# A change to a kernel

A Trainium2 kernel in Tile. Each change is traced through the code before it is run; then its result is given, and at the end why.

## The inputs

From the reference program:

~~~python
kernel_name = 'mk_adj_resnorm_d4_adj_64_5ce835'
~~~

The reference program's inputs, by name, type and shape:

~~~text
x: float32 [3327, 64]
adj: float32 [3327, 3327]
L0_gnn_t: float32 [1]
L1_gnn_att_W: float32 [128, 1]
L1_gnn_att_b: float32 [1]
L2_gnn_W: float32 [2, 128, 64]
L3_gnn_weight: float32 [64, 64]
L3_gnn_bias: float32 [64]
~~~

## The kernel

This version passes the check below. Parts that the changes do not touch are left out, as marked.

~~~python
from contextlib import ExitStack
import numpy as np
import concourse.bass as bass
import concourse.tile as tile
from concourse import mybir
from concourse.masks import make_identity
from concourse._compat import with_exitstack
F32 = mybir.dt.float32
BF16 = mybir.dt.bfloat16
I16 = mybir.dt.int16
I32 = mybir.dt.int32
AF = mybir.ActivationFunctionType
# ... lines 13 to 16 left out
N = 3327
NB = 26
NP = NB * P
D = 64
CW = 416
HALF = NP // 2
NBH = NB // 2
def slot(jb):
    return 2 * (jb % NBH) + jb // NBH
CPH = HALF // CW
QW = NP // 4
CPQ = QW // CW
EARLY = 4
LATE = 3
# ... lines 31 to 33 left out
FIRST_T = 8
BATCH_T = 2
# ... lines 36 to 70 left out
):
# ... lines 72 to 75 left out
    early = ctx.enter_context(tc.tile_pool(name="early", bufs=1))
    dram = ctx.enter_context(tc.tile_pool(name="dram", bufs=1, space=bass.MemoryType.DRAM))
    x0 = xpool.tile([P, NB, D], F32, tag="x", name="x0")
    for h, queue in enumerate((nc.sync, nc.scalar)):
        queue.dma_start(
            x0[:, h::2, :], x_in[h * HALF : (h + 1) * HALF].rearrange("(c p) d -> p c d", p=P)
# ... lines 82 to 108 left out
    kept = {}
    for jb in range(NB - 1, NB - EARLY - 1, -1):
        kept[jb] = early.tile([P, NP], F32, name=f"kept_{jb}")
    def keep(blocks):
        for jb in blocks:
            nc.sync.dma_start(kept[jb], adjT[jb * P : (jb + 1) * P, :])
    keep((NB - 1, NB - 2))
# ... lines 116 to 123 left out
    with nc.allow_non_contiguous_dma(reason="two short columns"):
        for h in range(2):
            rows = slice(h * D, (h + 1) * D)
# ... lines 127 to 151 left out
    for h in range(2):
        rows = slice(h * D, (h + 1) * D)
# ... lines 154 to 161 left out
    for h in range(2):
        rows, last = slice(h * D, (h + 1) * D), slice((h + 1) * D - 1, (h + 1) * D)
        nc.vector.tensor_scalar(all_m[rows, last], ident[rows, last], -1.0, None, ALU.add)
# ... lines 165 to 168 left out
    def block(pool, jb, **kw):
        at = pool.tile([P, NP], F32, **kw)
        nc.sync.dma_start(at, adjT[jb * P : (jb + 1) * P, :])
        return at
    fours = [(g, min(4, NBH - g)) for g in range(0, NBH, 4)]
    threes = [(g, min(3, NBH - g)) for g in range(0, NBH, 3)]
# ... lines 175 to 209 left out
            pt = ps.tile([P, 4 * P], F32, tag="pt", name=f"pt_{name}_{g}")
            for c in range(n):
                nc.tensor.transpose(pt[:width, c * P : (c + 1) * P], src[:, slot(g + c), :], ident)
            copy = nc.vector.tensor_copy if (g // 4) % 2 else nc.scalar.copy
            copy(dst[:width, g * P : (g + n) * P], pt[:width, : n * P])
    def by_half(v):
        return v.rearrange("p (n h) d -> p n h d", h=2)
    def stack_columns(ps, src, dst, name):
        pairs = by_half(src)
        for g in range(0, NBH, 4):
            n = min(4, NBH - g)
            pt = ps.tile([P, 4 * P], F32, tag="pt", name=f"pt_{name}_{g}")
            for c in range(n):
                nc.tensor.transpose(
                    pt[:, c * P : (c + 1) * P],
                    pairs[:, g + c].rearrange("p h d -> p (h d)"),
                    ident,
                )
            copy = nc.vector.tensor_copy if (g // 4) % 2 else nc.scalar.copy
            copy(dst[:, g * P : (g + n) * P], pt[:, : n * P])
    def to_rows(ps, src, width, name):
        per = 512 // width
        for g, n in ((0, 7), (7, 6), (13, 7), (20, 6)):
            pt = ps.tile([P, per, width], F32, tag="pr", name=f"pr_{name}_{g}")
            for c in range(n):
                nc.tensor.transpose(
                    pt[:, c, :], src[:width, (g + c) * P : (g + c + 1) * P], ident[:width, :width]
                )
            yield g, n, pt[:, :n, :]
    def layer_3_constants():
        nc.gpsimd.tensor_scalar(w3_dg, w3_dg, float(2**27), None, ALU.mult)
    def centred_weights(ps):
        pw = ps.tile([P, P], F32, name="pw_3")
        nc.tensor.matmul(pw, center, w3_dg, start=True, stop=True)
        nc.scalar.copy(w3_dg, pw)
    @with_exitstack
    def layers(ctx, x2, x3, begun_here, kept, ready, ahead_ctx, strm):
        cols = x2.rearrange("p n d -> p (n d)")
        carry = ctx.enter_context(tc.tile_pool(name="carry", bufs=1, reuse_waits="tile"))
        upto = carry.tile([P, 64], BF16, name="upto")
        nc.gpsimd.memset(upto[:, :32], 1.0)
        nc.gpsimd.memset(upto[:, 32:], 0.0)
        tb = carry.tile([P, 2, CW], BF16, name="tb")
        over = carry.tile([P, NP], BF16, name="over")
        t_rows = dram.tile([NB + 1, NP], BF16, name="t_rows")
        more_ctx = ExitStack()
        tm = more_ctx.enter_context(
            tc.tile_pool(name="tmask", bufs=1, reuse_waits="tile")
        ).tile([P, NP], BF16, name="tm")
        more = more_ctx.enter_context(tc.tile_pool(name="more", bufs=MORE, reuse_waits="tile"))
        in_order = ctx.enter_context(ExitStack())
# ... lines 261 to 267 stand in the diff
            if to_load:
                q = to_load.pop(0)
                h, jb = steps[q]
                ahead[q] = l3w.tile([P, HALF], F32, tag="ah", bufs=LOADS, name=f"ah_{h}_{jb}")
# ... lines 272 to 288 stand in the diff
        def masks(q):
# ... lines 290 to 296 stand in the diff
            Q = 32
            to = dst.rearrange("p (n k) -> p n k", k=P)
            for h in range(2):
                for f in range(D // Q):
                    rows = slice(h * D + f * Q, h * D + (f + 1) * Q)
                    for q in range(P // Q):
                        nodes = slice(q * Q, (q + 1) * Q)
                        nc.vector.transpose(
                            out=to[rows, :, nodes],
                            in_=by_half(src)[nodes, :, h, f * Q : (f + 1) * Q],
                        )
        def to_stack(ps, src, dst, g, n, copy, name):
            pt = ps.tile([P, 4 * P], F32, tag="pt", name=f"pt_{name}_{g}")
            for c in range(n):
                nc.tensor.transpose(
                    pt[:, c * P : (c + 1) * P],
                    by_half(src)[:, g + c].rearrange("p h d -> p (h d)"), ident,
                )
            copy(dst[:, g * P : (g + n) * P], pt[:, : n * P])
        def node_products(ps, hT, w, g, n, name):
            pt = ps.tile([P, 4, 2, D], F32, tag="pn", name=f"pn_{name}_{g}")
            for c in range(n):
                nc.tensor.matmul(
                    pt[:, c].rearrange("p h d -> p (h d)"),
                    hT[:, (g + c) * P : (g + c + 1) * P], w, start=True, stop=True,
                )
            return pt[:, :n]
        x2T = x3.rearrange("p n d -> p (n d)")
        hT = x2T
        l3c = ctx.enter_context(
            tc.tile_pool(name="l3c", bufs=1, space=PSUM, side="right", reuse_waits="tile")
        )
        banks = [l3c.tile([P, 2, 512], F32, name=f"cnt_{c}") for c in range(2)]
        cnt = [b[:, :, :CW] for b in banks]
        acc = [cnt[1 - c % 2][:, c // 2, :] for c in range(CPH)]
        pinned = ctx.enter_context(ExitStack())
        pinned.enter_context(
            tc.manual_schedule(engines={mybir.EngineType.DVE, mybir.EngineType.Activation})
# ... lines 335 to 341 stand in the diff
        def t_masks(jb):
            t_done.add(jb)
            for h, of in enumerate(halves_of(blocks[jb])):
                m = t_at.pop(0)
                t_at.append(m)
                nc.vector.tensor_scalar(m, of, 0.0, None, ALU.not_equal)
                t_made.append((jb, h, m))
        def t_counts():
            while t_made:
                jb, h, m = t_made.pop(0)
                for c in range(CPH):
                    nc.tensor.matmul(
                        t_ps[h][c * 32 : (c + 1) * 32, :], upto[:, 31 - jb : 63 - jb],
                        m[:, c * CW : (c + 1) * CW], start=(h, c) not in t_begun,
                        stop=len(t_done) == NB, skip_group_check=True,
                    )
                    t_begun.add((h, c))
        def t_out():
            for h in range(2):
                nc.vector.tensor_scalar(tb[:, h], t_ps[h], CLAMP, None, ALU.min)
            for c in range(CPH):
                nc.gpsimd.dma_start(
                    by_chunk(t_rows)[c], tb[c * 32 : c * 32 + NB + 1]
                )
        def first_masks():
            firsts = by_chunk(adjT.rearrange("(b p) i -> p b i", p=P)[0])
            m0 = l3m.tile([P, HALF], BF16, tag="mask", name="m0").bitcast(F32)
            m0 = m0.rearrange("p (h k) -> p h k", h=2)
            nc.gpsimd.memset(m0, 0.0)
            for c in range(CPH):
                nc.gpsimd.dma_start(m0[c * 32 : c * 32 + NB], firsts[c])
            return m0
        def first_weights(m0):
            nc.vector.tensor_scalar(m0, m0, 0.0, (NEIGH + 1) * STEP, ALU.not_equal, ALU.mult)
            nc.vector.scalar_tensor_tensor(m0, tb, -STEP, m0, op0=ALU.mult, op1=ALU.add)
            nc.vector.tensor_scalar(tb.bitcast(I16), m0, 0.0, None, ALU.max)
        with tc.tile_pool(
            name="l2p", bufs=2 if begun_here else 1, space=PSUM, reuse_waits="tile"
        ) as l2p:
            t_ps += [
                l2p.tile([P, 512], F32, bufs=1, tag=f"t{h}", name=f"t_{h}")[:, :CW]
                for h in range(2)
            ]
            for k in range(2):
                hw = lj
                nxt = cols
                begun = set()
                def turned(i):
                    to_stack(l2p, x2, hT, *groups[i], nc.scalar.copy, "x2")
                groups = fours if k else threes
                def top(i, copy=nc.vector.tensor_copy):
                    g, n = groups[i]
                    pn = node_products(l2p, hT, w2_dg[:, 2 * k, :], g, n, f"l2_{k}")
                    copy(by_half(hw)[:, g : g + n], pn)
                def bottom(c):
                    nc.tensor.matmul(
                        acc[c], w2_dg[:, 2 * k + 1, :], hT[:, c * CW : (c + 1) * CW],
                        start=c not in begun, stop=False, skip_group_check=True,
                    )
                    begun.add(c)
                def add(c, jb, last=False):
                    for h in range(2):
                        o = h * HALF + c * CW
                        nc.tensor.matmul(
                            acc[c][h * D : (h + 1) * D, :], hw[:, slot(jb), :],
                            blocks[jb][:, o : o + CW], start=c not in begun, stop=last,
                            skip_group_check=True,
                        )
                    begun.add(c)
                soon = [jb for jb in kept if jb >= NB - EARLY]
                others = [jb for jb in range(NB) if jb not in kept and jb not in ready]
# ... lines 413 to 429 stand in the diff
                    stay, end = stay[:-2], stay[-2:]
                    share = -(-len(others) // len(stay))
                    for i, jb in enumerate(stay):
                        order += [jb] + others[i * share : (i + 1) * share]
                blocks = {**ready, **kept}
                if k == 0 and not begun_here:
                    turned(0)
                    turned(1)
                    top(0, nc.scalar.copy)
                    turned(2)
                    top(1)
                    for c in range(CPH):
                        add(c, order[0])
                    turned(3)
                    top(2)
                    turned(4)
                    top(3)
                    for c in range(CPH):
                        add(c, order[1])
                    top(4)
                    for c in range(CPH):
                        bottom(c)
                    warm_t = small.tile([P, 1], F32, tag="warm", name="warm_t")
                    nc.scalar.activation(warm_t, ones, AF.Tanh)
                    order = order[2:]
                elif k == 0:
                    turned_by_squares(x2, hT)
                elif k:
                    top(0)
                    bottom(0)
                    bottom(1)
                    top(1)
                    bottom(2)
                    for c in range(CPH - 1):
                        add(c, order[0])
                    top(2)
                    bottom(CPH - 1)
                    add(CPH - 1, order[0])
                    top(3)
                seen, held = {}, {}
                for i, jb in enumerate(order):
                    if jb not in blocks:
                        if len(seen) % (UNDER_WAY + MORE) < MORE :
                            blocks[jb] = held[jb] = block(more, jb, tag="bt", name=f"bt_l2_{k}_{jb}")
                        else:
                            blocks[jb] = block(strm, jb, tag="at", name=f"at_l2_{k}_{jb}")
                        seen[jb] = blocks[jb]
# ... lines 477 to 485 stand in the diff
                            both_masks(b, at)
                    if k == 0 and begun_here:
                        if i == 8:
                            for c in range(CPH):
# ... lines 490 to 499 stand in the diff
                    nc.scalar.activation(nxt[:, c * CW : (c + 1) * CW], acc[c], AF.Tanh)
# ... lines 501 to 515 stand in the diff
        def count(c, q):
            for e in range(2):
                of = slice((2 * c + e) * CW, (2 * c + e + 1) * CW)
                nc.tensor.matmul(
                    cnt[c][:, e, :], tri, mask[q][:, of], start=True, stop=True,
                    skip_group_check=True,
                )
        def read(c, q, vector):
            if q >= len(steps):
                return
            h, jb = steps[q]
            w = l3w.tile(
                [P, 2, CW], BF16, tag=f"w{c}", bufs=LEAD + GROUP + 2, name=f"w_{h}_{jb}_{c}"
            )
            if vector:
                nc.vector.tensor_scalar(w.bitcast(I16), cnt[c], 0.0, None, ALU.max)
            else:
                nc.scalar.activation(w.bitcast(I16), cnt[c], AF.Relu)
            ws[q, c] = w
        def advance(c, q):
            if q + 1 >= len(steps):
                return
            count(c, q + 1)
        def rsqrt_of(v, w):
            nc.vector.tensor_scalar(v, v, 1.0 / D, LN_EPS, ALU.mult, ALU.add)
            return rsqrt(v, "ln", w)
        def spread(v, n):
            return v.unsqueeze(2).to_broadcast([P, n, D])
        ahead_ctx.close()
# ... lines 545 to 550 stand in the diff
        to_load += [q for q in range(len(steps)) if q not in mask]
        to_mask = list(to_load)
        consumed = list(to_load)
        l3n = ctx.enter_context(tc.tile_pool(name="l3n", bufs=1, reuse_waits="tile"))
        hid = l3n.tile([P, NB, D], F32, name="hid")
        sq = l3n.tile([P, NB, D], F32, name="sq")
        var = stat("l_var")
        s12 = l3n.tile([P, NB, 2, D], BF16, name="s12")
        s3 = l3n.tile([P, NB, D], BF16, name="s3")
        rr = sq
        l3w = ctx.enter_context(tc.tile_pool(name="l3w", bufs=2, reuse_waits="tile"))
        sf = l3n.tile([P, 2, P], BF16, name="sf")
        nc.gpsimd.memset(sf, 0.0)
        for _ in range(LOADS):
            load()
        y_all, e_all, p_all = (l3n.tile([P, NB], F32, name=f"root_{k}") for k in "yep")
        parts = ((10, 3), (7, 3), (4, 3), (0, 4))
        A, B, C, E = range(4)
        both = {}
        def slots(i):
            g, n = parts[i]
            return slice(2 * g, 2 * (g + n))
        def halves(t):
            return t.rearrange("p (n h) d -> p n h d", h=2)
        def with_x2(c):
            of = slice(c * CW, (c + 1) * CW)
            nc.vector.tensor_tensor(nxt[:, of], nxt[:, of], x2T[:, of], ALU.add)
        def finish(l3t, i):
            g, n = parts[i]
            pt = l3t.tile([P, 4, 2 * P], F32, tag="both", name=f"both_{i}")
            for k in range(n):
                nc.tensor.matmul(
                    pt[:, k, :], nxt[:, (g + k) * P : (g + k + 1) * P], both_m,
                    start=True, stop=True,
                )
            both[i] = [
                pt[:, :n, o : o + P].rearrange("p n (h d) -> p n h d", h=2) for o in (0, P)
            ]
        def squares(i):
            nc.scalar.activation(halves(sq[:, slots(i)]), both[i][0], AF.Square, scale=0.125)
        def sums(i):
            nc.vector.tensor_reduce(var[:, slots(i)], sq[:, slots(i)], axis=AX.X, op=ALU.add)
        def roots(sl):
            v, y, t, p = (t[:, sl] for t in (var, y_all, e_all, p_all))
            tt, stt = nc.vector.tensor_tensor, nc.vector.scalar_tensor_tensor
            nc.vector.tensor_scalar(v, v, LN_EPS, None, ALU.add)
            nc.vector.tensor_scalar(
                y.bitcast(I32), v.bitcast(I32), -0.5, ROOT_BITS, ALU.mult, ALU.add
            )
            tt(t, v, y, ALU.mult)
# ... lines 601 to 629 left out
        with tc.tile_pool(name="l3t", bufs=2, space=PSUM, reuse_waits="tile") as l3t:
# ... lines 631 to 634 left out
            finish(l3t, A)
            squares(A)
            chunk_end(1)
            sums(A)
            roots(slots(A))
            factor(A)
            with_x2(1)
            finish(l3t, B)
            squares(B)
            x3_of(A)
            sums(B)
            first_part(A)
            count(0, 0)
            read(0, 0, False)
            rest_of(A)
            chunk_end(0)
            roots(slots(B))
            with_x2(0)
            other_parts(A)
            finish(l3t, C)
            count(1, 0)
            squares(C)
            factor(B)
            x3_of(B)
            read(1, 0, False)
            sums(C)
            first_part(B)
            finish(l3t, E)
            rest_of(B)
            hid_out(C)
            squares(E)
            advance(0, 0)
            sums(E)
            read(0, 1, False)
            advance(1, 0)
            roots(slice(0, 2 * sum(parts[C])))
            read(1, 1, False)
            advance(0, 1)
            read(0, 2, False)
            advance(1, 1)
            read(1, 2, False)
            factor(C)
            factor(E)
            hid_out(E)
            advance(0, 2)
        l3a = ctx.enter_context(
            tc.tile_pool(name="l3a", bufs=2, space=PSUM, reuse_waits="tile")
        )
        acc, later = {}, []
        def acc_tile(name):
# ... lines 685 to 691 stand in the diff
                for e in range(2):
                    nc.tensor.matmul(
# ... lines 694 to 700 stand in the diff
                high(q, c)
            if last or c and len(later) == 2 * GROUP:
                for ql, cl in later:
                    if last and cl != c:
                        continue
                    for e in range(2):
                        nc.tensor.matmul(
                            acc[h, cl][e * D : (e + 1) * D, e, :], s3[:, slot(steps[ql][1]), :],
                            ws[ql, cl][:, e, :], start=False, stop=False,
                        )
                later[:] = [ql for ql in later if last and ql[1] > c]
                if last:
                    high(q, c)
        def first_rows():
            with nc.allow_non_contiguous_dma(reason="one row of each block"):
                for cg in range(CPH):
                    e = cg % 2
                    for h in range(2):
                        at = slice(cg * 32 + h * NBH, cg * 32 + (h + 1) * NBH)
                        nc.gpsimd.dma_start(
                            sf[at, 0, :],
                            s12[:1, h::2].rearrange("p n t d -> p n (t d)"),
                        )
                        nc.gpsimd.dma_start(sf[at, 1, e * D : (e + 1) * D], s3[:1, h::2])
        def first_products(h):
            for part in range(2):
                for cg in range(CPH):
                    of = slice(cg * 32, (cg + 1) * 32)
                    nc.tensor.matmul(
                        acc[h, cg // 2][:, cg % 2, :], sf[of, part], tb[of, h],
                        start=False, stop=False,
                    )
        def sums_out(h):
            accT = cols
            to = [
                accT[:, 2 * c * CW : 2 * (c + 1) * CW].rearrange("p (e k) -> p e k", e=2)
                for c in range(2)
            ]
            nc.scalar.activation(to[0], acc[h, 0], AF.Identity, bias=b3_sb)
            nc.vector.tensor_scalar(to[1], acc[h, 1], b3_sb, None, ALU.add)
            return accT
        def by_node(accT, pr, s):
            for b in range(s.start, s.stop):
                nc.tensor.matmul(
                    pr[:, b - s.start, :], accT[:, b * P : (b + 1) * P], center2,
                    start=True, stop=True,
                )
        def places(tile):
            return tile.rearrange("p e k -> p (e k)")[:, : NBH * D].rearrange(
                "p (n d) -> p n d", d=D
# ... lines 751 to 753 left out
        def store(queue, h, hh, s):
            o = h * HALF
            last = min(s.stop, (N - o) // P)
            queue.dma_start(
                out[o + s.start * P : o + last * P].rearrange("(c p) d -> p c d", p=P),
                hh[:, s.start : last],
            )
            return last < s.stop
        def half_out(h, accT):
            pr = places(acc_tile(f"pr_o_{h}"))
            xh, hh, sh = in_half(h)
            v = small.tile([P, NBH], F32, tag="v_out", name=f"v_out_{h}")
            by_node(accT, pr, slice(0, 6))
            yield
            by_node(accT, pr[:, 6:], slice(6, NBH))
            yield
            parts = (slice(0, 8), slice(8, NBH))
# ... lines 771 to 777 left out
            r = rsqrt_of(v, NBH)
# ... lines 779 to 783 left out
                store(nc.sync, h, hh, s)
                yield
        def last_out(h, accT):
            xh, hh, sh = in_half(h)
            v = small.tile([P, NBH], F32, tag="v_out", name=f"v_out_{h}")
            parts = (slice(0, 6), slice(6, 10), slice(10, NBH))
            prs = [places(t) for t in (*banks, acc_tile(f"pr_o_{h}"))]
            for pr, s in zip(prs, parts):
                by_node(accT, pr, s)
            def added(k):
                s = parts[k]
                nc.vector.tensor_tensor(hh[:, s], prs[k][:, : s.stop - s.start], xh[:, s], ALU.add)
                nc.scalar.activation(sh[:, s], hh[:, s], AF.Square)
            def summed(k):
                s = parts[k]
                nc.vector.tensor_reduce(v[:, s], sh[:, s], axis=AX.X, op=ALU.add)
            added(0)
            added(1)
            summed(0)
            added(2)
            summed(1)
            summed(2)
            r0, r = (small.tile([P, NBH], F32, tag=f"last_{k}", name=f"last_{k}") for k in range(2))
            nc.vector.tensor_scalar(v, v, 1.0 / D, LN_EPS, ALU.mult, ALU.add)
            nc.scalar.activation(r0, v, AF.Sqrt)
            nc.vector.reciprocal(r0, r0)
            nc.vector.tensor_tensor(r, v, r0, ALU.mult)
            nc.vector.tensor_tensor(r, r, r0, ALU.mult)
            nc.vector.scalar_tensor_tensor(r, r, -3.0, r0, op0=ALU.add, op1=ALU.mult)
            rows = N - h * HALF - (NBH - 1) * P
            for s, queue in zip(parts[::-1], (nc.sync, nc.scalar, nc.sync)):
                nc.vector.scalar_tensor_tensor(
                    hh[:, s], hh[:, s], -0.5, spread(r[:, s], s.stop - s.start),
                    op0=ALU.mult, op1=ALU.mult,
                )
                if s.stop == NBH:
                    nc.scalar.dma_start(out[N - rows :], hh[:rows, NBH - 1])
                store(queue, h, hh, s)
        def firsts_weighted():
            nonlocal m0
            first_weights(m0)
            m0 = None
        first_out = None
        with_step = [
            lambda: other_parts(B), lambda: first_part(C), lambda: rest_of(C),
            lambda: (other_parts(C), firsts_weighted()), lambda: first_part(E), lambda: rest_of(E),
            lambda: (other_parts(E), first_rows()), lambda: x3_later(C), lambda: x3_later(E),
        ]
        products(0, 0)
        advance(1, 2)
# ... lines 834 to 840 stand in the diff
            read(1, q, q % 2 == 1)
            if with_step:
                with_step.pop(0)()
            while consumed and consumed[0] <= q:
                consumed.pop(0)
            if to_mask and len(consumed) - len(to_mask) + (m0 is not None) < MASKS:
                masks(to_mask.pop(0))
            p = q - LEAD if q < NB + LEAD else q - LEAD - 1
            for c in range(2):
                if p and not turn:
                    products(p, c)
                if q < len(steps):
                    advance(c, q)
                if turn:
                    next(first_out)
            if first_out is not None and not turn:
                next(first_out, None)
        last_out(1, sums_out(1))
    with tc.tile_pool(name="l1", bufs=1) as l1:
        def l1_stat(name):
            return l1.tile([P, NB], F32, name=name)
        aa, g1, ga, xn, rxn, gs, gs2, gk, lpn, aav, gss, gks = (
            l1_stat(name)
            for name in ("aa", "g1", "ga", "xn", "rxn", "gs", "gs2", "gk", "lpn", "aav", "gss", "gks")
        )
        s, inv_s, gas, dl, al, xf, lf, rb = (
            l1_stat(name) for name in ("s", "inv_s", "gas", "dl", "al", "xf", "lf", "rb")
        )
        vq = l1.tile([P, 3, NB], F32, name="vq")
        rq = l1.tile([P, 2, NB], F32, name="rq")
        r2 = l1.tile([P, 2, NB], F32, name="r2")
        flag = l1.tile([1, 1], I32, name="flag")
        xc = xpool.tile([P, NB, D], F32, tag="x", name="xc")
        vec, sca = nc.vector.tensor_tensor, nc.vector.tensor_scalar
        stt = nc.vector.scalar_tensor_tensor
        with tc.tile_pool(name="l1a", bufs=1) as l1a, tc.tile_pool(
            name="l1ap", bufs=1, space=PSUM
        ) as l1ap:
            v = l1a.tile([P, NB], F32, name="v")
            sums = l1a.tile([P, NB], F32, name="sums")
            sq = l1a.tile([P, NB, D], F32, name="sq_c")
            xT = l1a.tile([P, HALF], F32, name="xT_0")
            idle = l1ap.tile([P, 4 * P], F32, name="idle")
            for _ in range(3):
                nc.tensor.matmul(idle, ident, center_4, start=True, stop=True)
            pw = l1ap.tile([P, 4], F32, name="pw")
            attw_c = l1a.tile([P, 4], F32, name="attw_c")
            halves = (slice(0, None, 2), slice(1, None, 2))
            for h in halves:
                nc.vector.tensor_reduce(sums[:, h], x0[:, h, :], axis=AX.X, op=ALU.add)
            for h in halves:
                stt(
                    xc[:, h, :], sums[:, h].unsqueeze(2).to_broadcast([P, NBH, D]), -1.0 / D,
                    x0[:, h, :], op0=ALU.mult, op1=ALU.add,
                )
            for h, c in zip(halves, (x0, xc)):
                nc.gpsimd.tensor_tensor(
                    lj[:, h, : D - 1], c[:, h, : D - 1],
                    c[:, h, D - 1 : D].to_broadcast([P, NBH, D - 1]), ALU.subtract,
                )
            pr = l1ap.tile([P, NBH, 2, 2], F32, name="pr")
            turned = []
            for i, g in enumerate(range(0, NBH, 4)):
                n = min(4, NBH - g)
# ... lines 905 to 916 left out
                turned.append((g, n))
# ... lines 918 to 928 left out
            for i, (g, n) in enumerate(turned):
# ... lines 930 to 961 left out
        def near_sphere(mT, ljT_0, xm, sq_e, t_e, rows_63):
# ... lines 963 to 966 left out
            ) as n1c, ExitStack() as pairs:
# ... lines 968 to 971 left out
                ljT = [ljT_0, n1.tile([P, HALF], F32, name="ljT_1")]
                ri = mT.rearrange("p (n d) -> p n d", d=D)
                riT = n1.tile([P, HALF], F32, name="riT")
# ... lines 975 to 986 left out
                order = [
                    b + NBH * h
# ... lines 989 to 992 left out
                def load(cp, jb):
                    of = slice(cp * 2 * CW, (cp + 1) * 2 * CW)
                    if jb in kept:
                        return kept[jb].rearrange("p (h k) -> p h k", h=2)[:, :, of]
                    at = n1r.tile([P, 2, 2 * CW], F32, tag="at", name=f"at1_{cp}_{jb}")
                    rows = adjT[jb * P : (jb + 1) * P, :].rearrange("p (h k) -> p h k", h=2)
                    nc.sync.dma_start(at, rows[:, :, of])
                    return at
                orders = (order, sorted(order, key=lambda jb: jb in kept))
                tiles = [(cp, jb, ci) for cp in range(2) for jb in orders[cp] for ci in range(2)]
                us, pqs, a_s, accs, changes, sums = {}, {}, {}, {}, [], []
                def attention(pair):
# ... lines 1005 to 1007 left out
                    at, sl = load(cp, jb), slot(jb)
# ... lines 1009 to 1014 left out
                    chunks = (slice(0, CW), slice(CW, 2 * CW))
                    if pair:
                        sigmoid(slice(0, 2 * CW))
                    wide = slice(0, 2 * CW)
                    for of in chunks if pair < 2 else (wide,):
                        if not pair:
                            sigmoid(of)
                        nc.gpsimd.tensor_tensor(sg[:, :, of], sg[:, :, of], at[:, :, of], ALU.mult)
                        for ci, c in enumerate(chunks):
# ... lines 1024 to 1026 left out
                def products(t):
# ... lines 1028 to 1031 left out
                    of = slice(jb % NBH * P, (jb % NBH + 1) * P)
                    pq = n1q.tile([P, 2, 512], F32, tag="pq", name=f"pq_{t}")[:, :, :CW]
                    for h in range(2):
                        rows = slice(h * D, (h + 1) * D)
                        nc.tensor.matmul(
                            pq[:, h, :], ljT[h != jb // NBH][rows, of],
# ... lines 1038 to 1040 left out
                def linear(t):
                    if t >= len(tiles):
                        return
                    one = slice(slot(tiles[t][1]), slot(tiles[t][1]) + 1)
                    a_s[t] = n1w.tile(TW, F32, tag="a", bufs=3, name=f"a_{t}")
                    stt(a_s[t], pqs[t], CUBIC_PLUS, us.pop(t), op0=ALU.add, op1=ALU.mult)
# ... lines 1047 to 1049 left out
                def gather(t):
                    cp, jb, ci = tiles[t]
                    w = n1w.tile(TW, F32, tag="v", name=f"v_{t}")
                    stt(w, pqs.pop(t), CUBIC_REST, a_s.pop(t), op0=ALU.add, op1=ALU.mult)
                    while sums:
                        sums.pop(0)()
# ... lines 1056 to 1065 left out
                    if jb == orders[cp][-1]:
                        of = slice((2 * cp + ci) * CW, (2 * cp + ci + 1) * CW)
                        sums.append(lambda: nc.scalar.copy(mT[:, of], accs[cp, ci]))
                        if t + 1 == len(tiles):
                            while sums:
                                sums.pop(0)()
# ... lines 1072 to 1081 left out
                def spread_left(first):
                    nc.sync.dma_start(lf_rows, lfT)
                    for h in range(2):
                        of = slice(h * HALF + first * P, (h + 1) * HALF)
                        nc.sync.dma_start(
                            lb[:, of].rearrange("p (n k) -> p n k", k=P),
                            lf_rows[2 * first + h :: 2, :].partition_broadcast(P),
# ... lines 1089 to 1104 left out
                def change_over(b, n):
                    of = slice(b * P, (b + n) * P)
# ... lines 1107 to 1115 left out
                def made(pt, make, b, n, at_once=True):
                    dst, src = make(pt, b, n)
                    def copy(to=nc.scalar.copy):
                        to(dst, src)
                        if make is right and b < 9:
                            if at_once:
                                change_over(b, n)
                            else:
                                changes.append((b, n))
                    return copy
                def rows_of_i(first, last):
                    sl = slice(2 * first, 2 * last)
# ... lines 1128 to 1148 left out
                ):
                    copy = nc.vector.tensor_copy
                    keep((NB - 3, NB - 4))
                    def scaled(b, n):
                        sl = slice(2 * b, 2 * (b + n))
# ... lines 1154 to 1165 left out
                    rows_of_i(8, NBH)
# ... lines 1167 to 1170 left out
                    after = n1.tile([P, 1], F32, name="after")
# ... lines 1172 to 1176 left out
                    next(start)
# ... lines 1178 to 1189 left out
                    next(start)
# ... lines 1191 to 1209 left out
                    list(attention(1))
                    rows_of_sums(order[0])
# ... lines 1212 to 1215 left out
                    list(attention(2))
                    for t in range(len(tiles)):
                        linear(t + 1)
                        if t == 0:
                            by_rows()
                            rows_of_sums(order[1])
                        gather(t)
                        if t % 2 == 0:
                            list(attention(t // 2 + 3))
                            if t // 2 + 2 < NB:
                                rows_of_sums(order[t // 2 + 2])
                        if t in (4, 10):
                            change_over(*changes.pop(0))
                        if t == 8:
                            spread_left(7)
                        if t == len(tiles) - 4:
                            of = slice(0, 2 * CW)
# ... lines 1233 to 1259 left out
        def near_end(mT, ljT, xm, sq_e, t_e, rows_63, x2):
# ... lines 1261 to 1265 left out
            ) as l1m:
# ... lines 1267 to 1288 left out
                def halves_of(v):
                    return v.rearrange("p (n h) d -> p n h d", h=2)
# ... lines 1291 to 1294 left out
                def slots(g, n):
                    return slice(2 * g, 2 * (g + n))
# ... lines 1297 to 1307 left out
                def m_out(g, n):
                    nc.scalar.copy(halves_of(x2[:, slots(g, n)]), m_of(g))
                def squares(g, n):
                    sl = slice(2 * (g - 6), 2 * (g - 6 + n))
                    nc.scalar.activation(halves_of(sqm[:, sl]), m_of(g), AF.Square)
                def x_times_m(c):
                    sl = slice(c * CW, (c + 1) * CW)
                    vec(xm[:, sl], mT[:, sl], ljT[:, sl], mul)
                pe = l1t.tile([P, NBH, 2], F32, name="pe")
                def p_of(first, last):
                    for k in range(first, last):
# ... lines 1319 to 1346 left out
                p_of(0, NBH)
# ... lines 1348 to 1363 left out
                first = in_bank("first_w")
                nc.tensor.transpose(first[:, :P], all_m[:, :P], ident)
                nc.tensor.matmul(
                    first[:, P : 2 * P], center, w2_dg[:, 0, :], start=True, stop=True
# ... lines 1368 to 1372 left out
                nc.scalar.copy(all_mT, first[:, :P])
                nc.scalar.activation(w_x, first[:, P : 2 * P], AF.Copy, scale=rows_63)
# ... lines 1375 to 1469 left out
        def any_norm(m, x1):
            keep((NB - 3, NB - 4))
# ... lines 1472 to 1493 left out
            with tc.tile_pool(name="g1", bufs=1) as gp:
# ... lines 1495 to 1507 left out
                ) as gap:
                    for k, (scale, dst) in enumerate(((1.0, xrT), (-2.0, xdT), (-2.0, xeT))):
# ... lines 1510 to 1534 left out
                with tc.tile_pool(name="g1w", bufs=1) as gw, tc.tile_pool(
                    name="g1acc", bufs=1, space=PSUM
                ) as gacc, tc.tile_pool(name="g1p", bufs=2, space=PSUM) as gpp:
                    for q in range(NP // CW):
                        of = slice(q * CW, (q + 1) * CW)
                        acc = gacc.tile([D + 1, CW], F32, tag="acc", name=f"accg_{q}")
                        for jb in range(NB):
                            k = f"{q}_{jb}"
                            at = gw.tile([P, CW], F32, tag="at", bufs=2, name=f"atg_{k}")
                            nc.sync.dma_start(at, adjT[jb * P : (jb + 1) * P, of])
# ... lines 1545 to 1558 left out
                            nc.gpsimd.tensor_tensor(sg, sg, at, ALU.mult)
# ... lines 1560 to 1588 left out
                with tc.tile_pool(name="g1t", bufs=2, space=PSUM) as gt:
                    for i, (g, n, pt) in enumerate(to_rows(gt, mT, D + 1, "m")):
# ... lines 1591 to 1636 left out
        def blocks_ahead(arm):
# ... lines 1638 to 1644 left out
            all_kept, ready = dict(kept), {}
            first = NB - EARLY - LATE
            at = {jb: late.tile([P, NP], F32, name=f"kept_{jb}") for jb in range(first, first + LATE)}
            for jb in (*range(first + 1, first + LATE), first):
                nc.sync.dma_start(at[jb], adjT[jb * P : (jb + 1) * P, :])
                all_kept[jb] = at[jb]
            for jb in range(UNDER_WAY):
                ready[jb] = block(strm, jb, tag="at", name=f"at_l2_0_{jb}")
# ... lines 1653 to 1655 left out
        with tc.If(n_below == 0) as norms:
            with ExitStack() as arm:
                with tc.tile_pool(name="n1m", bufs=1) as n1m:
                    mT = n1m.tile([P, HALF], F32, name="mT")
                    ljT_0 = n1m.tile([P, HALF], F32, name="ljT_0")
# ... lines 1661 to 1680 left out
def kernel(x, adj, L0_gnn_t, L1_gnn_att_W, L1_gnn_att_b, L2_gnn_W, L3_gnn_weight, L3_gnn_bias):
# ... lines 1682 to 1697 left out
    args = [
        nc.dram_tensor(name, a.shape, mybir.dt.from_np(a.dtype), kind="ExternalInput").ap()
        for name, a in arrays.items()
    ]
    args.append(nc.dram_tensor("out_0", (N, D), F32, kind="ExternalOutput").ap())
# ... lines 1703 to 1706 left out
~~~

## The check

Each version is built for the chip and then run in the instruction-level simulator with its race detector on. The run must end, and the outputs must be finite and agree with the reference within bounds. A version can fail by a data race, a semaphore race, a deadlock, NaN or inf, wrong values, a read of memory that it has not written, or a refusal by the build. The simulator fills memory that was never written with NaN and refuses most reads of bytes that still belong to an earlier tile. Tile gives a tile its slot at its first write; tiles of one tag take their slots in the order in which the code first writes them, while other ready work may be reordered; a deadlock over slots is found when the kernel is built.

## Change 1, to the kernel above

~~~diff
--- before.py
+++ after.py
@@ -261,7 +261,7 @@
         in_order.enter_context(
             tc.manual_schedule(engines={mybir.EngineType.PE, mybir.EngineType.Pool})
         )
-        steps = [(h, jb) for h in range(2) for jb in range(NB - 1, -1, -1)]
+        steps = []
         mask, ws = {}, {}
         ahead, to_load = {}, []
         def load():
@@ -272,17 +272,13 @@
                 nc.sync.dma_start(
                     ahead[q], adjT[jb * P : (jb + 1) * P, h * HALF : (h + 1) * HALF]
                 )
-        no_row = []
-        def first_row(keep):
-            while len(no_row) > keep:
-                q = no_row.pop(0)
-                h, jb = steps[q]
-                half = slice(h * HALF, (h + 1) * HALF)
-                nc.scalar.dma_start(mask[q][:1, :], t_rows[jb + 1 : jb + 2, half])
         resident = {}
         def both_masks(jb, at):
             nc.vector.tensor_scalar(at, blocks[jb], 0.0, None, ALU.not_equal)
             resident[jb] = at
+            if jb not in t_done:
+                t_done.add(jb)
+                t_made.extend((jb, h, m) for h, m in enumerate(halves_of(at)))
         def slots_of(jb):
             at = kept[jb].bitcast(BF16)
             return at[:, :NP], at[:, NP:]
@@ -290,7 +286,8 @@
             h, jb = steps[q]
             mask[q] = l3m.tile([P, HALF], BF16, tag="mask", name=f"mask_{h}_{jb}")
             nc.vector.tensor_scalar(mask[q], ahead.pop(q), 0.0, None, ALU.not_equal)
-            no_row.append(q)
+            half = slice(h * HALF, (h + 1) * HALF)
+            nc.gpsimd.dma_start(mask[q][:1, :], t_rows[jb + 1 : jb + 2, half])
             load()
         groups = fours
         def turned_by_squares(src, dst):
@@ -335,7 +332,10 @@
         )
         def by_chunk(rows):
             return rows.rearrange("b (h c k) -> c b h k", h=2, c=CPH)
-        t_done, t_made, t_begun, t_ps = set(), [], set(), []
+        t_done, t_made, t_begun, t_ps, t_ends = set(), [], set(), [], []
+        def rows_of(jbs):
+            for jb in jbs:
+                nc.gpsimd.dma_start(resident[jb][:1, :], t_rows[jb + 1 : jb + 2, :])
         def halves_of(t):
             return [t[:, h * HALF : (h + 1) * HALF] for h in range(2)]
         t_at = halves_of(tm) + halves_of(over)
@@ -413,17 +413,16 @@
                 order = list(ready)
                 if k:
                     end = [jb for jb in kept if jb not in soon]
-                    for i, jb in enumerate(soon):
-                        order.insert(2 * i + 1, jb)
-                    order += others
+                    r = len(order)
+                    order += soon + others
                     place = {
-                        0: [(soon[0], over)],
-                        1: list(zip(soon[1:3], slots_of(soon[0]))),
-                        3: list(zip((soon[3], end[0]), slots_of(soon[1]))),
-                        6: [(order[6], slots_of(soon[2])[0])],
-                        7: list(zip(end[1:], slots_of(soon[3]))),
-                        8: [(order[8], slots_of(soon[2])[1])],
+                        1: [(soon[0], over)],
+                        r: list(zip(soon[1:3], slots_of(soon[0]))),
+                        r + 1: list(zip((soon[3], end[0]), slots_of(soon[1]))),
+                        r + 3: list(zip(end[1:], slots_of(soon[3]))),
                     }
+                    for i, at in zip((-2, -1), slots_of(soon[2])):
+                        place[len(order) + i] = [(order[i], at)]
                     t_at = halves_of(tm)
                 else:
                     stay = list(kept)
@@ -477,9 +476,11 @@
                     if i or not k:
                         for c in range(CPH):
                             add(c, jb)
-                    if jb not in t_done and (k or i >= FIRST_T):
+                    if k and len(t_made) > 2 * BATCH_T:
+                        t_counts()
+                    if jb not in t_done and jb not in kept and (k or i >= FIRST_T):
                         t_masks(jb)
-                        if len(t_made) == len(t_at) or len(t_done) == NB:
+                        if len(t_made) >= len(t_at):
                             t_counts()
                     if k:
                         for b, at in place.get(i, ()):
@@ -490,10 +491,13 @@
                                 bottom(c)
                             warm_t = small.tile([P, 1], F32, tag="warm", name="warm_t")
                             nc.scalar.activation(warm_t, hT[:, :1], AF.Tanh)
-                    if k and i == 8 + len(t_left):
+                    if k and len(t_done) == NB and not t_ends:
+                        t_ends.append(i)
+                        t_counts()
                         t_out()
-                        for b, at in resident.items():
-                            nc.gpsimd.dma_start(at[:1, :], t_rows[b + 1 : b + 2, :])
+                        rows_of(resident)
+                if k:
+                    rows_of(order[-2:])
                 def chunk_end(c):
                     for jb in end:
                         add(c, jb, jb == end[-1])
@@ -501,15 +505,8 @@
                 if k:
                     break
                 t_counts()
-                t_left = [jb for jb in order if jb not in t_done and jb not in kept]
-                last_t = [jb for jb in kept if jb not in t_done]
-                for i, jb in enumerate(last_t):
-                    t_masks(jb)
-                    if i % BATCH_T == BATCH_T - 1 and jb != last_t[-1]:
-                        t_counts()
                 for c in range(CPH):
                     chunk_end(c)
-                t_counts()
                 last = sorted(list(seen)[-UNDER_WAY - MORE :], key=lambda jb: jb not in held)
                 ready = {jb: seen[jb] for jb in last}
                 hT = nxt
@@ -545,6 +542,18 @@
         more_ctx.close()
         l3m = ctx.enter_context(tc.tile_pool(name="l3m", bufs=MASKS, reuse_waits="tile"))
         m0 = first_masks()
+        here = list(resident)
+        rest = [jb for jb in range(NB) if jb not in resident]
+        rest.sort(key=lambda jb: next(i for i, g in enumerate((10, 7, 4, 0)) if jb % NBH >= g))
+        for h in range(2):
+            n = len(here) - (4 if h == 0 else 0)
+            mixed = here[:-n]
+            late_here = here[-n:]
+            for i, jb in enumerate(rest):
+                mixed.append(jb)
+                while late_here and (i + 1) * n >= (n - len(late_here) + 1) * len(rest):
+                    mixed.append(late_here.pop(0))
+            steps += [(h, jb) for jb in mixed]
         for q, (h, jb) in enumerate(steps):
             if jb in resident:
                 mask[q] = resident[jb][:, h * HALF : (h + 1) * HALF]
@@ -685,7 +694,7 @@
             return l3a.tile([P, 2, 512], F32, tag="acc", name=name)
         def products(q, c):
             h, jb = steps[q]
-            first, last = jb == NB - 1, jb == 0
+            first, last = q % NB == 0, q % NB == NB - 1
             if first:
                 acc[h, c] = acc_tile(f"acc3_{h}_{c}")[:, :, :CW]
             def high(q, c):
@@ -694,7 +703,7 @@
                         acc[h, c][:, e, :], s12[:, slot(jb)].rearrange("p t d -> p (t d)"),
                         ws[q, c][:, e, :], start=first, stop=last,
                     )
-            if c and jb == 6:
+            if c and q % NB == NB - 4:
                 first_products(h)
             later.append((q, c))
             if not last:
@@ -834,7 +843,6 @@
         products(0, 1)
         for q in range(LEAD, len(steps) + LEAD + 1):
             turn = q == NB + LEAD
-            first_row(1 if to_mask else 0)
             read(0, q, False)
             if turn:
                 first_out = half_out(0, sums_out(0))
~~~

### Trace

1. The diff, hunk by hunk.
- H1: `steps` starts as `[]`.
- H2: `no_row`/`first_row` go. `both_masks` now also adds `jb` to `t_done` and queues the two halves of the resident mask in `t_made`.
- H3: `masks(q)` patches row 0 of `mask[q]` from `t_rows` at once, on `nc.gpsimd` instead of `nc.scalar`.
- H4: new `t_ends` and `rows_of`, which DMAs `t_rows[jb+1]` into row 0 of `resident[jb]`.
- H5: k=1 `order = ready + soon + others`; new `place` keys 1, r, r+1, r+3, len−2, len−1.
- H6: extra `t_counts()` when `len(t_made) > 2*BATCH_T`; `t_masks` skips kept blocks; flush test becomes `>=`.
- H7: `t_out()` fires once `len(t_done) == NB`; `rows_of(order[-2:])` follows the loop.
- H8: the k=0 tail no longer masks kept blocks.
- H9: `steps` is built from `here` and `rest`.
- H10: `first`/`last` from `q % NB`; `first_products` at `q % NB == 22`.
- H11: `first_row` call dropped.

2. Is `steps` read while empty? `load` reads it only under `if to_load`, and `to_load` is filled after H9. `count`, `read`, `advance` and `masks` are called later still.

3. The sets. Kept: 25, 24, 23, 22 (`soon`), then 20, 21, 19 (`end`), 7 in all. r = UNDER_WAY + MORE, whose values are left out. At k=1, `order` has r + 4 + (19 − r) = 23 entries, i = 0..22. The old keys (6 and 8 naming non-kept blocks after four inserts at 1, 3, 5, 7) fit r near 5. For r = 1 key `r` would overwrite key 1; `ready` includes both pools' tiles, so r ≥ 2 if each count is at least 1.

4. Are kept blocks overwritten before their last `add`?
- i=r: order[r]=25 is added, then `slots_of(25)` takes masks of 24 and 23.
- i=r+1: 24 is added, then its bytes take masks of 22 and 20. Block 24 was read for its mask at i=r.
- i=r+2: 23 is added; its slots are written at i=21 and 22.
- i=r+3: 22 is added, then takes masks of 21 and 19.
- The `end` blocks are never overwritten, so `chunk_end` reads them intact.
In each trip `add(c, jb)` stands above the `place` loop, so every write follows the last read.

5. Does `over` still hold uncounted masks at i=1? The k=0 tail keeps `t_counts()`, which drains `t_made`, and k=1 sets `t_at = halves_of(tm)`. `over` is free when block 25 is masked into it.

6. Rotation of `t_at`. At k=0, four slots and only `t_masks` feeds the queue: flush at 4 entries. At k=1 there are two slots; each `t_masks` adds 2 entries, so `len(t_made) >= 2` always flushes in the same trip. No `tm` half is rewritten uncounted. The change from `==` to `>=` covers entries queued by `both_masks`.

7. When does `t_done` reach 26? With 7 `stay` blocks cut to 5 and interleaved, k=0 masks every non-kept block with i ≥ 8. Those left are early blocks: the k=0 `ready` ones and the first of `others`. At k=1 these are the lowest-numbered of `others`, at i = r+4 onward. All seven kept blocks are done by i=r+3. With r=5 and about 6 left, completion falls near i=14. The last two of `order` are late k=0 blocks, already in `t_done`, so `both_masks` at i=21, 22 queues nothing. In any case `t_done` holds all 26 by i=22, so `t_out` fires.

8. Are masks counted before row 0 is patched? H7 runs `t_counts()`, then `t_out()`, then `rows_of(resident)`. Every resident mask is read by its count matmul before the DMA replaces row 0. Blocks made resident after `t_out` are order[−2:], patched after the loop. If one were patched twice, the same `t_rows` row lands twice on one tile, a tracked write after write.

9. Flags on `t_ps`. `start=(h, c) not in t_begun` is unchanged: each c is its own 32-partition quadrant, each h its own bank. `stop=len(t_done) == NB` may now be true for several matmuls in the last flush, or false on the true last one when the final `t_masks` flush comes first. In that case `t_done.add(jb)` precedes the flush, so it is true. The Trainium skill, PSUM — Partial Sum Buffer, states that the last-matmul flag has no effect on the written bits. The sums are unaffected, and the count over `upto` is order-free.

10. H3: the patch reads `t_rows`, a DRAM pool tile written in `t_out` well above. It writes `mask[q][:1]` after the `tensor_scalar` that first writes the tile, and before `count` reads it. bf16 to bf16 from GpSimd is legal. Pool is under `manual_schedule`; the DMA waits on a DVE op traced just before it, which waits only on earlier-traced loads and releases. All pinned queues follow trace order, so no cycle forms.

11. H9 numbers. `here` = 25, 24, 23, 22, 20, 21, 19, order[21], order[22]: 9 blocks; `rest` = 17. For h=0: n=5, `mixed` = 25, 24, 23, 22, then 17 + 5, total 26. The last pop needs 17·5 ≥ 5·17, true. For h=1: n=9, `here[:-9]` = [], total 26. `q % NB` therefore marks the first and last step of each half. Steps 0..3 remain 25..22, resident, as before.

12. Does any step depend on descending order? `count` uses `start=True, stop=True`; the carry enters by row 0 from `t_rows[jb+1]`. Accumulation into `acc` is order-free. `first_products` at step 22 lies after the start at 0 and before the stop at 25, and after `first_rows` (with_step item 7).

13. Are `s12`/`s3` written before products read them? Parts by `jb % 13`: A 10–12, B 7–9, C 4–6, E 0–3. Steps 0–2 are A, step 3 (22) is B. `rest` is sorted A, B, C, E. Its A members are 10, 11, 12 less any resident; late pops come after i=3, 6, 10, 13, 16: blocks 20 (B), 21 (B), 19 (C), then the last two. With LEAD left out, `with_step` item j runs in the trip p=j, and for j ≥ 1 before product j: `other_parts(B)` at p=0 (product 0 is traced before the loop), C complete at p=3, E complete at p=6. The steps after index 3 are A or B first (7, 8, 9 unless resident), and 19 comes at index 4+11+2=17. A C block cannot be reached before p=4, nor an E block before p=7: at least A/B/C members of `rest` precede it. The bodies of the part functions are left out.

14. Slots of `mask` and `ah`. In h=1, steps 26.. start with non-resident blocks, interleaved about two to one. `masks` is issued only while `len(consumed) - len(to_mask) + (m0 is not None) < MASKS`, unchanged, so the tag is never oversubscribed. Is `mask[q+1]` present at `advance(c, q)`? First non-resident step is 4, as the old step 4 (21, in `end`, resident) was not. In trip q=LEAD=3 (prologue ends at `advance(1, 2)`), `masks(4)` is issued before `advance(c, 3)`, provided 0 + 1 < MASKS. At q=4: step 4 is consumed, difference 0 after `masks(4)` and the pop, so `masks(5)` is issued before `advance(c, 4)`. One mask per trip keeps one ahead; MASKS ≥ 2 is needed and its value is left out, but a lookahead pool with `m0` counted implies it.

15. Weighing. No overwritten operand, unwritten read or broken group was found. The riskiest new access is `count` reading `mask[q+1]` in the trip in which it is masked and patched; `masks(to_mask.pop(0))` standing above `advance(c, q)` closes it. The forecast is a pass.

Verdict before the run: it passes the check (chance of passing: 73 in 100).

### Result

The version passed the check. It also gave the right result on a Trainium2 chip.

## Why change 1 passed

A near version read memory that it had not written, or went out of bounds:

~~~text
RuntimeError: Attempt to read data for sbuf tensor s12_2831 (id: 457) accessed memory that's potentially conflicting with
  - at_l2_1_11_2777 (line 170, id: 450)
~~~

From that version to this one:

~~~diff
--- before.py
+++ after.py
@@ -545,4 +545,5 @@
         here = list(resident)
         rest = [jb for jb in range(NB) if jb not in resident]
+        rest.sort(key=lambda jb: next(i for i, g in enumerate((10, 7, 4, 0)) if jb % NBH >= g))
         for h in range(2):
             n = len(here) - (4 if h == 0 else 0)
~~~

The fragile place is the order of the new `steps`. `products(p, c)` reads `s12[:, slot(jb)]`, while `s12` is still being filled part by part when that loop starts: `parts = ((10, 3), (7, 3), (4, 3), (0, 4))` cover `jb % NBH` in 10–12, 7–9, 4–6 and 0–3, and the work for C and E is traced through `with_step`, one item a trip, E's in items four to six counted from zero. The bodies of those functions are left out. The rule comes from the code and the check: a step's `s12` slot must be written, in trace order, before its `products`, and the simulator refuses most reads of bytes that still belong to an earlier tile.

For h=0, `here[:-n]` gives 25, 24, 23, 22, so step 4 is `rest[0]`. The line `rest.sort(key=lambda jb: ... (10, 7, 4, 0) ...)` puts A and B blocks there and defers C and E.

Without it `rest` ascends, so step 4 is the lowest non-resident block, likely block 0, of part E, reached with item four, before items five and six. The message fits: a read of `s12_2831` met bytes of `at_l2_1_11_2777`, a block tile from the layer before. It does not name the block read. The earlier kernel was protected by `range(NB - 1, -1, -1)`, which starts 25 to 20. The sorted version also gave the right result on the chip.

The trace in hindsight. Step 13 decided it: it tied the A, B, C, E sort of `rest` to the `with_step` order. Step 12's "item 7" is the seventh item, number six as step 13 counts, and step 9 takes back in its next sentence the false `stop` that it first allows. Steps 3, 7, 13 and 14 rested on left-out values or guesses: r near 5, completion near i=14, LEAD=3, MASKS ≥ 2, and the part functions' bodies. The pass settles that `mask[q+1]` exists at `advance` and that `t_out` fires in time. Step 15 named `count`'s read of `mask[q+1]` as riskiest; the one fault shown, in the near version, is the `s12` read.

To carry over. When a change reorders the steps of a loop whose operand tile is filled part by part inside that same loop, list for each early step the part it reads and the trip in which that part's write is traced.
